# A change to a kernel

A Trainium2 kernel in raw Bass. Each change is traced through the code before it is run; then its result is given, and at the end why.

## The inputs

From the reference program:

~~~python
kernel_name = 'mk_sandwich_d1_jaxref_r4_3f0395'
_drawn_inputs = setup_inputs
def setup_inputs(seed: int=0):
    np.random.seed(seed)
    _w = jnp.asarray
    def _L0_attn_setup():
        import jax, jax.numpy as jnp
        import numpy as np
        D_MODEL = 256
        N_HEADS = 16
        D_HEAD = D_MODEL // N_HEADS
        SCALE = 1.0 / np.sqrt(D_HEAD).astype(np.float32)
        def _feature_map(x):
            return jax.nn.elu(x) + 1.0
        key = jax.random.key(seed)
        ks = jax.random.split(key, 7)
        b, s = (4, 512)
        w = 1.0 / np.sqrt(D_MODEL).astype(np.float32)
        return {'x': jax.random.normal(ks[0], (b, s, D_MODEL), dtype=jnp.float32), 'Wq': jax.random.normal(ks[1], (D_MODEL, D_MODEL), dtype=jnp.float32) * w, 'Wk': jax.random.normal(ks[2], (D_MODEL, D_MODEL), dtype=jnp.float32) * w, 'Wv': jax.random.normal(ks[3], (D_MODEL, D_MODEL), dtype=jnp.float32) * w, 'Wo': jax.random.normal(ks[4], (D_MODEL, D_MODEL), dtype=jnp.float32) * w, 'Wg': jax.random.normal(ks[5], (N_HEADS, D_MODEL), dtype=jnp.float32) * w, 'bg': jax.random.normal(ks[6], (N_HEADS,), dtype=jnp.float32) * 0.02}
    _L0_attn_in = _L0_attn_setup()
    def _L0_ffn_setup():
        import jax, jax.numpy as jnp
        import numpy as np
        EXPERTS = 8
        TOP_K = 2
        def swiglu(x, w1, w2, w3):
            h = x @ w1
            return h * jax.nn.sigmoid(h) * (x @ w2) @ w3
        key = jax.random.key(seed)
        ks = jax.random.split(key, 9)
        B, S, D = (4, 512, 256)
        H = 2 * D
        s = 0.02
        x = jax.random.normal(ks[0], (B, S, D), dtype=jnp.float32)
        gate_w = jax.random.normal(ks[1], (D, EXPERTS), dtype=jnp.float32) * s
        ew1 = jax.random.normal(ks[2], (EXPERTS, D, H), dtype=jnp.float32) * s
        ew2 = jax.random.normal(ks[3], (EXPERTS, D, H), dtype=jnp.float32) * s
        ew3 = jax.random.normal(ks[4], (EXPERTS, H, D), dtype=jnp.float32) * s
        sw1 = jax.random.normal(ks[5], (D, H), dtype=jnp.float32) * s
        sw2 = jax.random.normal(ks[6], (D, H), dtype=jnp.float32) * s
        sw3 = jax.random.normal(ks[7], (H, D), dtype=jnp.float32) * s
        return {'x': x, 'gate_w': gate_w, 'ew1': ew1, 'ew2': ew2, 'ew3': ew3, 'sw1': sw1, 'sw2': sw2, 'sw3': sw3}
    _L0_ffn_in = _L0_ffn_setup()
    _d = {'L0_attn_x': _L0_attn_in['x'], 'L0_attn_Wq': _L0_attn_in['Wq'], 'L0_attn_Wk': _L0_attn_in['Wk'], 'L0_attn_Wv': _L0_attn_in['Wv'], 'L0_attn_Wo': _L0_attn_in['Wo'], 'L0_attn_Wg': _L0_attn_in['Wg'], 'L0_attn_bg': _L0_attn_in['bg'], 'L0_ffn_gate_w': _L0_ffn_in['gate_w'], 'L0_ffn_ew1': _L0_ffn_in['ew1'], 'L0_ffn_ew2': _L0_ffn_in['ew2'], 'L0_ffn_ew3': _L0_ffn_in['ew3'], 'L0_ffn_sw1': _L0_ffn_in['sw1'], 'L0_ffn_sw2': _L0_ffn_in['sw2'], 'L0_ffn_sw3': _L0_ffn_in['sw3']}
    _x0 = _d['L0_attn_x']
    _d['L0_attn_x'] = jax.random.normal(jax.random.fold_in(jax.random.key(seed), 1), (2, 2048, 256), dtype=_x0.dtype)
    del _x0
    return _d
def setup_inputs(seed=0):
    import zlib
    import numpy as np
    out = dict(_drawn_inputs(seed))
    spreads = {}
    factors = {'L0_attn_bg': 2.829}
    for name, (base, spread) in spreads.items():
        noise = np.random.default_rng([zlib.crc32(name.encode()), seed]).standard_normal(out[name].shape)
        drawn = base * np.exp(spread * noise) if base else spread * noise
        out[name] = jnp.asarray(drawn.astype(out[name].dtype))
    for name, factor in factors.items():
        out[name] = (out[name] * factor).astype(out[name].dtype)
    return out
~~~

## The kernel

This version passes the check below. Parts that the changes do not touch are left out, as marked.

~~~python
from contextlib import ExitStack
import concourse.bass as bass
from concourse import mybir
ALU = mybir.AluOpType
ACT = mybir.ActivationFunctionType
F32 = mybir.dt.float32
F16 = mybir.dt.float16
BF16 = mybir.dt.bfloat16
U32 = mybir.dt.uint32
I32 = mybir.dt.int32
AX_X = mybir.AxisListType.X
RMAX = bass.bass_isa.ReduceOp.max
EPS = 1e-5
def sandwich_kernel(nc, x, Wq, Wk, Wv, Wo, Wg, bg, gate_w, ew1, ew2, ew3, sw1, sw2, sw3, out):
    P = 128
    B, SEQ, D = x.shape
# ... lines 17 to 21 left out
    GR = HEADS // GH
    C = SEQ // P
    TOK = B * SEQ
    E = gate_w.shape[1]
    TOPK = 2
    H = ew1.shape[2]
    HC = H // P
    NE = E + 1
    HEAD = 2
    GROUPS = ((0, 2), (2, 4), (4, 9))
    TS = 64
    NU = P // TS
# ... lines 34 to 39 left out
    PAIRS, SINGLES, SLOTS = 31, 9, 32
# ... lines 41 to 44 left out
    EARLY = 6
# ... lines 46 to 49 left out
    with ctx:
        def sem(name):
            return ctx.enter_context(nc.semaphore(name))
        def sb(name, shape, dt=F32):
            return ctx.enter_context(nc.sbuf_tensor(name, shape, dt))
# ... lines 55 to 57 left out
        out_by_step = out.rearrange("b (c p) d -> c p b d", p=P)
        bank = [ctx.enter_context(nc.psum_tensor(f"bank{n}", [P, 512], F32)) for n in range(8)]
        W = sb("W", [P, NE, 3, MW])
        W16 = W[:].rearrange("p e m n -> p (e m n)").bitcast(F16).rearrange(
            "p (e m s n) -> p e m s n", e=NE, m=3, s=2)
        ident = sb("ident", [P, P])
        half_neg = sb("half_neg", [P, 2])
        wmax = sb("wmax", [P, 2, NE])
        wpart2 = sb("wpart2", [P, NE - HEAD, 3])
        w_scale = sb("w_scale", [P, 3, NE])
        tab = sb("tab", [1, 2, 2 * SLOTS], I32)
        iota8 = sb("iota8", [P, E])
        away9 = sb("away9", [P, NE])
        capoff = sb("capoff", [P, E])
        rowid = sb("rowid", [P, 1])
        total = sb("total", [P, E])
        pad_row = sb("pad_row", [P, E], U32)
        zrow = sb("zrow", [P, DX])
# ... lines 76 to 82 stand in the diff
        s_init = sem("s_init")
        s_vinit = sem("s_vinit")
        dve_chain = sem("dve_chain")
        phase_a = ExitStack()
        def sa(name, shape, dt=F32):
# ... lines 88 to 95 left out
        A = GR * B
        BATCH = 4
        NB = BATCH * B
# ... lines 99 to 151 left out
        before = sa("before", [P, E, NB + 1], BF16)
        fresh = sa("fresh", [P, E, NB + 1], BF16)
        slot = sa("slot", [P, E, NB])
# ... lines 155 to 169 left out
        S = {n: sem(n) for n in names}
# ... lines 171 to 196 left out
        def settle(eng):
            eng.nop(nofuse=True)
# ... lines 199 to 202 left out
        def need(eng, sem, n):
            if n > 0:
                eng.wait_ge(sem, n)
# ... lines 206 to 226 left out
        def share_largest(eng, spread, n):
            first, end = GROUPS[n]
            eng.wait_ge(s_wmax, n + 1)
            eng.dma_start(largest_d[n][:, :], wmax[:, 0, first:end]).then_inc(s_wlargest, 16)
# ... lines 231 to 297 left out
        def scalar_a(act, first_units):
# ... lines 299 to 371 left out
            def values(s):
                need(act, S["v_done"], s + 1)
                need(act, S["PV_done"], B * (s - 1))
                for u in range(NU):
                    own = slice(u * TS, (u + 1) * TS)
# ... lines 377 to 420 left out
        def pool_a(pool):
            made = [0]
            def link(ins):
                made[0] += 1
                ins.then_inc(s_init, 1)
                pool.wait_ge(s_init, made[0])
# ... lines 427 to 462 left out
            def rstd(rs, sh, mv, n, s, stats, ready, used):
                need(pool, S[stats], B * (s + 1))
                need(pool, S[ready], 4 * s)
                settle(pool)
                pool.tensor_scalar(ve[:, n, :], mv[s % 2][:, :, 1], EPS, None, ALU.add).then_inc(S[ready], 1)
                pool.tensor_scalar(nm[:, n, :], mv[s % 2][:, :, 0], -1.0, None, ALU.mult).then_inc(S[ready], 1)
                need(pool, S[ready], 4 * s + 1)
                need(pool, S[used], B * (s - 1))
                pool.tensor_tensor(rs[s % 2][:, :], ve[:, n, :], half_neg[:, 0:B], ALU.pow).then_inc(S[ready], 1)
                need(pool, S[ready], 4 * s + 3)
                pool.tensor_tensor(sh[s % 2][:, :], nm[:, n, :], rs[s % 2][:, :], ALU.mult).then_inc(S[ready], 1)
# ... lines 474 to 516 left out
        def tensor_a(pe, first_units):
# ... lines 518 to 569 left out
            def scores(s, b):
# ... lines 571 to 573 left out
                for g in range(GR):
                    for u in range(NU):
                        own = slice(u * TS, (u + 1) * TS)
                        for w in range(2):
                            rows = slice(w * TS, (w + 1) * TS)
                            last = mm(pA[w][own, :].rearrange("p (c g t) -> p c g t", c=4, g=GR)[:, :, g, :],
# ... lines 580 to 582 left out
            def update(s):
                need(pe, S["kd_ready"], 2 * (s + 1))
                need(pe, S["v_ready"], NU * (s + 1))
                for b in range(B):
                    for g in range(GR):
                        for r in range(HP):
                            last = mm(pU[r * 32:(r + 1) * 32, 0:NU * A * 32]
# ... lines 590 to 594 left out
            def recall(s):
# ... lines 596 to 598 left out
                for u in range(NU):
                    need(pe, S["state_ready"], NU * s + u)
                    for b in range(B):
                        for g in range(GR):
                            col = (b * GR + g) * TS
                            for r in range(HP):
                                rows = slice(r * 32, (r + 1) * 32)
                                mm(pY[u][rows, col:col + TS], state[rows, (2 * s + u) % 4, b * GR + g, :],
                                   qg[s % 2][rows, u, b, g, :], start=(b == 0 and g == 0), stop=False,
                                   skip_group_check=True)
            def attend(s, b):
                for w in range(2):
                    need(pe, S["probs_ready"], 2 * B * s + 2 * b + w + 1)
                    need(pe, S["v_ready"], NU * (s + 1))
                    for g in range(GR):
                        col = (b * GR + g) * TS
                        for even in range(2):
                            for r in (2 * w, 2 * w + 1):
                                c = (r % 2) * 2 + even
                                lo = 0 if even else DH
                                for u in range(NU):
                                    own = slice(u * TS, (u + 1) * TS)
                                    last = mm(pY[u][r * 32:(r + 1) * 32, col:col + TS],
                                              vpu[s % 2][own, u, b, g * GH + 2 * r + even, lo:lo + 2 * DH],
                                              probs[own, b, w, c, g, :], start=False, stop=(even == 1),
                                              skip_group_check=True)
# ... lines 625 to 630 left out
            def project_o(s):
                need(pe, S["yT_ready"], NU * (s + 1))
                need(pe, S["ln_ready"], B * s)
                for b in range(B):
                    for g in range(GR):
                        last = mm(pY[b][:, 0:D], yT[s % 2][:, b * GR + g, :], wT[:, 3, g, :],
                                  start=(g == 0), stop=(g == GR - 1))
                last.then_inc(S["o_done"], 1)
            def turn_xn2(s):
# ... lines 640 to 642 left out
                for k in range(KC):
                    for b in range(B):
                        last = nc.tensor.transpose(X1[:, (k * B + b) * P:(k * B + b + 1) * P],
                                                   xn2[s % XB][:, b, k * P:(k + 1) * P], ident[:, :])
                last.then_inc(S["xn2T_done"], 1)
            def route(s):
# ... lines 649 to 651 left out
                for b in range(B):
                    for k in range(KC):
                        last = mm(X0[:, b * E:(b + 1) * E], xn2T[:, k, b * P:(b + 1) * P], gw[:, k, :],
# ... lines 655 to 682 left out
        def scales(link, dve, spread, n):
            V = nc.vector
            first, end = GROUPS[n]
# ... lines 686 to 695 left out
        def vector_a(dve, first_units):
# ... lines 697 to 820 left out
            def choose(q):
                steps = slice(q * BATCH, (q + 1) * BATCH)
# ... lines 823 to 829 left out
                V.tensor_tensor(oh[:, :, :, :].rearrange("p n k e -> p (n k) e"),
                                iota8[:, :].unsqueeze(1).broadcast_to([P, NB * TOPK, E]),
                                choice_all[:, steps, :].rearrange("p c n -> p (c n)").unsqueeze(2)
                                .broadcast_to([P, NB * TOPK, E]), ALU.is_equal).then_inc(rt, 1)
# ... lines 834 to 837 left out
                V.tensor_tensor(chosen[:, :, 1:NB + 1], oh[:, :, 0, :].rearrange("p n e -> p e n"),
                                oh[:, :, 1, :].rearrange("p n e -> p e n"), ALU.add).then_inc(rt, 1)
                need(dve, rt, 7 * q + 5)
                V.tensor_tensor_scan(free2(before[:, :, :]), free2(fresh[:, :, :]), free2(chosen[:, :, :]), 0.0,
                                     ALU.mult, ALU.add).then_inc(S["chosen_ready"], 1)
            def place_rows(q):
                steps = slice(q * BATCH, (q + 1) * BATCH)
                need(dve, S["prefix_done"], q + 1)
                V.tensor_tensor(slot[:, :, :], X0[:, 64:64 + NB * E].rearrange("p (e n) -> p e n", n=NB),
                                capoff[:, :].unsqueeze(2).broadcast_to([P, E, NB]), ALU.add).then_inc(S["slot_ready"], 1)
                need(dve, S["slot_ready"], q + 1)
                V.tensor_tensor(oh[:, :, :, :], oh[:, :, :, :],
                                slot[:, :, :].rearrange("p e n -> p n e").unsqueeze(2)
                                .broadcast_to([P, NB, TOPK, E]), ALU.mult).then_inc(rt, 1)
                need(dve, rt, 7 * q + 6)
                V.tensor_reduce(place_all[:, steps, :].rearrange("p c n -> p (c n)"),
                                oh[:, :, :, :].rearrange("p n k e -> p (n k) e"), AX_X, ALU.add).then_inc(rt, 1)
                need(dve, rt, 7 * q + 7)
                V.tensor_copy(posi[:, steps, :], place_all[:, steps, :]).then_inc(S["pos_ready"], 1)
            n = [0]
            def link(ins):
                n[0] += 1
                ins.then_inc(dve_chain, 1)
                dve.wait_ge(dve_chain, n[0])
# ... lines 862 to 866 left out
            def largest_of_parts():
                dve.wait_ge(s_wpart, 3 * HEAD)
                V.tensor_reduce(wmax[:, 0, 0:HEAD], wpart[:, :, :], AX_X, ALU.max).then_inc(s_wmax, 1)
# ... lines 870 to 915 left out
            V.tensor_copy(total[:, :], X1[:, 0:E]).then_inc(s_counted, 1)
# ... lines 917 to 927 left out
        tb = sc("tb", [1, 3, 2 * SLOTS])
        tg = sc("tg", [1, 3, 2 * SLOTS, E])
# ... lines 930 to 939 left out
        gh = [[sc(f"gh{n}_{m}", [P, 512], F16) for m in range(2)] for n in range(2)]
        gl = [[sc(f"gl{n}_{m}", [P, 512], F16) for m in range(2)] for n in range(2)]
# ... lines 942 to 947 left out
        MIXED = 4
        cmb = wtmp_p[:, :, :].rearrange("p m n -> p (m n)")[:, 0:MIXED * B * D]\
            .rearrange("p (c b d) -> p c b d", c=MIXED, b=B)
        lnc = [sc(f"lnc{n}", [P, B, D]) for n in range(2)]
        lnc += [wtmp_p[:, :, :].rearrange("p m n -> p (m n)")[:, (MIXED + n) * B * D:(MIXED + n + 1) * B * D]
                .rearrange("p (b d) -> p b d", b=B) for n in range(1)]
        LN = len(lnc)
        stc = [sc(f"stc{n}", [P, B, 6]) for n in range(2)]
        mvc = [sc(f"mvc{n}", [P, B, 2]) for n in range(2)]
        vec = [sc(f"vec{n}", [P, B]) for n in range(2)]
        rsc = [sc(f"rsc{n}", [P, B]) for n in range(2)]
        shiftc = [sc(f"shiftc{n}", [P, B]) for n in range(2)]
        pH1, pH2, pYB, pT = (bank[0], bank[4]), (bank[1], bank[7]), bank[2:4], bank[5:7]
        namesB = ("late_chain pool_split xtT_done xh_ready xl_ready h1_done h2_done"
                  " ggT_done silu_ready gg_ready gh_ready gl_ready y_done yo_ready tag_ready second_ready dest_ready wrow_ready").split()
        T = {n: sem("b_" + n) for n in namesB}
# ... lines 964 to 967 left out
        U = {n: sem("c_" + n) for n in namesC}
        x1_loaded = sem("x1_loaded")
        ya_loaded = [sem(f"ya_loaded{n}") for n in range(2)]
        out_stored = [sem(f"out_stored{n}") for n in range(LN)]
        last_stored = sem("last_stored")
# ... lines 973 to 980 left out
        shared = [Unit("shared", c, 2) for c in range(C)]
# ... lines 982 to 984 left out
        NUNIT, T0 = len(units), EARLY + len(routed)
# ... lines 986 to 992 left out
        for q, t in enumerate(shared):
            t.q = q
        tile_unit = {t.j + r: t for t in routed for r in range(t.tiles)}
        def rows_upto(u):
            return sum(t.tiles if t.routed else 1 for t in units[:u + 1])
        def tags_upto(q):
            return sum(4 + t.tiles for t in routed[:q + 1])
        def halves_upto(u):
            return units[u].half0 + units[u].halves if u >= 0 else 0
        def unit_at(u):
            return units[u] if 0 <= u < NUNIT else None
# ... lines 1004 to 1015 stand in the diff
        PLAIN = (C - 2, C - 1)
        x1_of = {k: xt[k % 2][:, :, 0:D] for k in PLAIN}
        def from_bank(c):
            return order[c] > EARLY
        def sums_upto(c):
            return sum(1 if from_bank(k) else 2 for k in range(c + 1))
        def bank_sums_upto(c):
            return sum(from_bank(k) for k in range(c + 1))
        def entry(eng, row, t, least, most):
            at = (t.kind == "single") * SLOTS + t.n
            return eng.value_load(tab[0:1, row, at:at + 1], min_val=least, max_val=most)
        def expert_of(eng, t):
            if not t.routed:
                return bass.ds(0, 1)
            if t.q == 0:
                eng.wait_ge(s_tab, 1)
            return bass.ds(entry(eng, 0, t, 1, E), 1)
# ... lines 1033 to 1041 left out
        def sync_b(sp):
            def load(t):
                if t.routed:
                    if t.q == 0:
                        for s in range(C - XB, C):
                            need_dma(sp, scattered, s, B * TOPK)
                        sp.wait_ge(s_padded, 16 * E)
# ... lines 1049 to 1058 left out
                else:
                    need_dma(sp, xT_stored, t.n)
                    if t.q >= 2:
                        sp.wait_ge(T["xl_ready"], shared[t.q - 2].u + 1)
                    sp.dma_start(xsT[t.q % 2][:, :], xT_d[t.n]).then_inc(xsT_loaded[t.q % 2], 16)
            def load_rows(c):
# ... lines 1065 to 1067 left out
                need(sp, U["mix1"], sums_upto(c - 2))
                sp.dma_start(ya[c % 2].rearrange("p b k d -> p b (k d)"), yt_by_step[order[c]]).then_inc(ya_loaded[c % 2], 16)
            def load_x1():
                for n in range(2):
                    sp.wait_ge(x1_stored[n], 16 * C // 2)
                sp.wait_ge(T["xtT_done"], len(routed))
                sp.wait_ge(T["wrow_ready"], len(routed))
# ... lines 1075 to 1082 stand in the diff
                    row = sp.value_load(pad_row[0:1, e:e + 1], min_val=0, max_val=ZERO - P)
                    sp.dma_start(xs_d[bass.ds(row, P), :], zrow[:, :]).then_inc(s_padded, 16)
            sp.wait_ge(S["v_done"], C)
            load(units[0])
            load(units[1])
            yield
            for u in range(ENDS):
# ... lines 1090 to 1096 left out
                    load_rows(c)
                if u == T0 + 2:
                    load_x1()
            for c in PLAIN:
# ... lines 1101 to 1107 stand in the diff
            pe.wait_ge(S["probs_ready"], 2 * B * C)
            pe.wait_ge(S["um_ready"], C)
            pe.wait_ge(S["kd_ready"], 2 * C)
            pe.wait_ge(S["kT_ready"], C)
            def turn_x(t):
# ... lines 1113 to 1115 left out
                for k in range(KC):
                    for r in range(t.tiles):
                        last = nc.tensor.transpose(pT[t.q % 2][:, (k * t.tiles + r) * P:(k * t.tiles + r + 1) * P],
                                                   xt[t.q % 2][:, r, k * P:(k + 1) * P], ident[:, :])
                last.then_inc(T["xtT_done"], 1)
            def hidden(t, e, h):
                n = t.half0 + h
                R = t.rows
                x_h, x_l = (a[t.u % 2][:, 0:KC * R].rearrange("p (k r) -> p k r", k=KC) for a in (xh, xl))
                pe.wait_ge(T["xl_ready"], t.u + 1)
                for m, dst, done in ((0, pH1, "h1_done"), (1, pH2, "h2_done")):
                    bank_free(n, m)
                    for i in range(t.blocks):
                        c = h * t.blocks + i
                        for k in range(KC):
                            at = k * H + c * P
                            for s, a in ((0, x_h), (0, x_l), (1, x_h)):
                                last = mm(dst[n % 2][:, i * R:(i + 1) * R], W16[:, e, m, s, at:at + P], a[:, k, :],
                                          start=(k == 0 and s == 0 and a is x_h), stop=(k == KC - 1 and s == 1))
                    last.then_inc(T[done], 1)
# ... lines 1136 to 1142 left out
            def hidden_rows(t, e, m):
# ... lines 1144 to 1148 left out
                for k in range(KC):
                    for s, a in ((0, x_h), (1, x_h), (0, x_l)):
                        last = mm(dst[n % 2][:, :], a[:, k, :], W16[:, e, m, s, k * H:(k + 1) * H],
                                  start=(k == 0 and s == 0 and a is x_h), stop=(k == KC - 1 and a is x_l))
                last.then_inc(T["h1_done" if m == 0 else "h2_done"], 1)
            def turn_gated(t):
                n = t.half0
                pe.wait_ge(T["gg_ready"], n + 1)
                for c in range(HC):
                    last = nc.tensor.transpose(pH1[n % 2][:, c * P:(c + 1) * P], gg[n % 2][:, c * P:(c + 1) * P],
                                               ident[:, :])
                last.then_inc(T["ggT_done"], 1)
            def project(t, e):
                if t.u >= 2 and t.u - 2 <= T0:
                    pe.wait_ge(T["yo_ready"], rows_upto(t.u - 2))
                elif t.u >= 2:
# ... lines 1165 to 1179 stand in the diff
            hidden(one, e_of[0], 0)
            hidden(one, e_of[0], 1)
            hidden(two, e_of[1], 0)
            yield
# ... lines 1184 to 1186 left out
            project(one, e_of.pop(0))
# ... lines 1188 to 1222 left out
        def scalar_b(act):
# ... lines 1224 to 1238 left out
            def high_x(t):
                R = KC * t.rows
# ... lines 1241 to 1252 left out
            def weights_of_rows(t, e):
                x, done = xt[t.q % 2], tags_upto(t.q - 1)
                far, own, part = chosen2[:, 0, 0:t.tiles], chosen2[:, 1, 0:t.tiles], chosen2[:, 2, 0:t.tiles]
                act.wait_ge(T["tag_ready"], done + 2)
                need(act, T["wrow_ready"], t.q)
                act.activation(far, tag[:, t.j:t.j + t.tiles, 1], ACT.Abs).then_inc(T["tag_ready"], 1)
                act.wait_ge(T["tag_ready"], done + 3)
                act.activation(own, far, ACT.Relu, scale=-1.0, bias=1.0).then_inc(T["tag_ready"], 1)
                act.wait_ge(T["tag_ready"], done + 4)
                for r in range(t.tiles):
                    act.activation(part[:, r:r + 1], x[:, r, D + 3:D + 4], ACT.Identity, scale=own[:, r:r + 1],
                                   bias=x[:, r, D + 2:D + 3]).then_inc(T["tag_ready"], 1)
# ... lines 1265 to 1267 left out
            def rows_out(t, e):
                act.wait_ge(T["y_done"], t.u + 1)
# ... lines 1270 to 1276 left out
                if t.routed:
                    act.wait_ge(T["wrow_ready"], t.q + 1)
                    for r in range(t.tiles):
                        act.activation(ysh[:, ETILES + (t.j + r) % RING, :], pYB[t.u % 2][:, r * D:(r + 1) * D], ACT.Copy,
                                       scale=wrow[:, t.j + r:t.j + r + 1]).then_inc(T["yo_ready"], 1)
                else:
# ... lines 1283 to 1291 stand in the diff
            matrices = iter([(e, m) for e in range(HEAD + AHEAD, NE) for m in range(3)])
            def load_matrices():
                e, m = next(matrices, (None, None))
                if e is not None:
# ... lines 1296 to 1359 left out
        def vector_b(dve):
            V = nc.vector
            n = [0]
            def link(ins):
                n[0] += 1
                ins.then_inc(T["late_chain"], 1)
                dve.wait_ge(T["late_chain"], n[0])
            A_, M_ = ALU.add, ALU.mult
            zero = te[:, 13, :]
            tiles, pairs, cum = te[:, 0, :], te[:, 1, :], te[:, 2, :]
            used, single = te[:, 4, :], te[:, 5, :]
            ends, starts, rows = (te[:, 6, :], te[:, 7, :]), (te[:, 8, :], te[:, 9, :]), (te[:, 10, :], te[:, 11, :])
            def tiles_of_experts():
# ... lines 1373 to 1380 left out
                link(V.tensor_tensor(te[:, 3, :], cum, pairs, ALU.subtract))
                link(V.tensor_scalar(te[:, 3, :], te[:, 3, :], -1.0, float(PAIRS), M_, A_))
                link(V.scalar_tensor_tensor(used, te[:, 3, :], 0.0, pairs, ALU.max, ALU.min))
                link(V.scalar_tensor_tensor(single, used, -2.0, tiles, M_, A_))
            def rows_of_experts():
                for k, count in enumerate((used, single)):
                    link(V.tensor_tensor_scan(ends[k], count, zero, 0.0, A_, A_))
                    link(V.tensor_tensor(starts[k], ends[k], count, ALU.subtract))
                link(V.scalar_tensor_tensor(rows[0], starts[0], -float(R2), capoff[:, :], M_, A_))
                link(V.scalar_tensor_tensor(te[:, 12, :], used, float(R2), capoff[:, :], M_, A_))
                link(V.scalar_tensor_tensor(rows[1], starts[1], -float(P), te[:, 12, :], M_, A_))
# ... lines 1392 to 1409 stand in the diff
                link(V.tensor_tensor(tb[:, 0, :], tb[:, 0, :], shift, ALU.mult))
                V.scalar_tensor_tensor(tab[:, 1, :], tb[:, 0, :], float(ZERO), tb[:, 1, :], ALU.add, ALU.add)\
                 .then_inc(s_tab, 1)
            def largest_of(e, m):
                if m == 0:
                    dve.wait_ge(s_w[e], 16 * 3)
                link(V.tensor_reduce(wpart2[:, e - HEAD, m:m + 1], W[:, e, m].unsqueeze(1), AX_X, ALU.max,
                                     apply_absolute_value=True))
            def largest_of_group(n):
                first, end = GROUPS[n]
                V.tensor_reduce(wmax[:, 0, first:end], wpart2[:, first - HEAD:end - HEAD, :], AX_X, ALU.max)\
                 .then_inc(s_wmax, 1)
            pieces = [(e, m) for e in range(HEAD, NE) for m in range(3)]
            first_group = 3 * (GROUPS[1][1] - GROUPS[1][0])
            rest = pieces[first_group:]
            assert first_group == 6
            def beside(u, gap):
                turn, n = 3 * (u - 1) + gap - 1, 2 * (u - 4) + gap // 2
                if turn < 3:
                    largest_of(*pieces[2 * turn])
                    largest_of(*pieces[2 * turn + 1])
                    if turn == 2:
                        largest_of_group(1)
                elif turn == 3:
# ... lines 1434 to 1443 stand in the diff
                elif u == SHARE[1] + 1 and gap == 1:
                    scales(link, dve, spread_b[1], 2)
                elif gap != 1 and n < len(rest):
                    largest_of(*rest[n])
# ... lines 1448 to 1450 left out
            def add_rows(c):
                dve.wait_ge(U["mix1"], sums_upto(c))
                if from_bank(c):
                    a, t = cmb[:, c % MIXED].rearrange("p b d -> p (b d)"), shared[order[c]]
                    dve.wait_ge(T["y_done"], t.u + 1)
                    V.scalar_tensor_tensor(a, pYB[t.u % 2][:, :], w_scale[:, 2, 0:1], a, ALU.mult, ALU.add)\
                     .then_inc(U["mix2"], 1)
            def add_residual(c):
                need(dve, x1_loaded, 32)
                for b in range(B):
                    dve.wait_ge(U["lnc_ready"], B * c + b + 1)
                    V.tensor_tensor(lnc[c % LN][:, b, :], lnc[c % LN][:, b, :], x1_of[c][:, b, :], ALU.add)\
                     .then_inc(U["sum_ready"], 1)
            def stats_of(c):
                for b in range(B):
                    if from_bank(c):
                        dve.wait_ge(U["mix2"], bank_sums_upto(c))
                    V.bn_stats(stc[c % 2][:, b, :], cmb[:, c % MIXED, b, :]).then_inc(U["stat1"], 1)
            def spread_of(c):
                z = c % 2
                need(dve, U["shift_ready"], c - 1)
                for b in range(B):
                    dve.wait_ge(U["stat1"], B * c + b + 1)
                    settle(dve)
                    V.bn_aggr(mvc[z][:, b, :], stc[z][:, b, :]).then_inc(U["stats_ready"], 1)
# ... lines 1476 to 1481 stand in the diff
                need(dve, U["lnc_ready"], B * (c - 1))
                V.scalar_tensor_tensor(shiftc[z][:, :], mvc[z][:, :, 0], -1.0, rsc[z][:, :],
                                       ALU.mult, ALU.mult).then_inc(U["shift_ready"], 1)
            def low_g(t, h):
                n = t.half0 + h
                dve.wait_ge(T["gh_ready"], n + 1)
                need(dve, T["y_done"], t.u - 1)
                V.tensor_tensor(gl[t.u % 2][h][:, :], (pH1 if t.kind == "single" else pH2)[n % 2][:, :],
                                gh[t.u % 2][h][:, :], ALU.subtract).then_inc(T["gl_ready"], 1)
# ... lines 1491 to 1499 left out
            def low_x(t):
                R = KC * t.rows
                dve.wait_ge(T["xh_ready"], t.u + 1)
                need(dve, T["h2_done"], halves_upto(t.u - 2))
                V.tensor_tensor(xl[t.u % 2][:, 0:R], (pT if t.routed else xsT)[t.q % 2][:, 0:R],
                                xh[t.u % 2][:, 0:R], ALU.subtract).then_inc(T["xl_ready"], 1)
# ... lines 1506 to 1522 left out
            gated(two, 1, e_of[1])
            low_g(two, 1)
            beside(1, 2)
            waiting = None
# ... lines 1527 to 1532 stand in the diff
                    low_g(prev, 0)
                if waiting is not None:
                    shift(waiting)
                beside(u, 0)
# ... lines 1537 to 1565 stand in the diff
            def split(e):
                done = 11 * (e - HEAD)
                pool.wait_ge(experts_split, e - 1)
                for m in range(3):
                    pool.tensor_scalar(wtmp_p[:, m, :], W[:, e, m], w_scale[:, 1, e:e + 1], 1.0,
                                       ALU.mult, ALU.mult).then_inc(T["pool_split"], 1)
                for m in range(3):
                    pool.wait_ge(T["pool_split"], done + 3 + m)
                    settle(pool)
                    pool.tensor_copy(W16[:, e, m, 0, :], wtmp_p[:, m, :]).then_inc(T["pool_split"], 1)
                for m in range(3):
                    pool.wait_ge(T["pool_split"], done + 4 + m)
                    for k in range(2):
                        half = slice(k * MW // 2, (k + 1) * MW // 2)
                        last = m == 2 and k == 1
                        if last:
                            pool.wait_ge(T["pool_split"], done + 11)
                        pool.tensor_tensor(W16[:, e, m, 1, half], wtmp_p[:, m, half], W16[:, e, m, 0, half],
                                           ALU.subtract).then_inc(experts_split if last else T["pool_split"], 1)
            def scatter(j):
# ... lines 1586 to 1590 left out
                pool.tensor_scalar(dest[:, j:j + 1], tag[:, j, 0:1], spare[:, j % LANES:j % LANES + 1], second[:, :],
                                   ALU.min, ALU.add).then_inc(T["dest_ready"], 1)
# ... lines 1593 to 1611 left out
        def pool_c(pool):
            def add_first(c):
                need_dma(pool, ya_loaded, c)
                need(pool, U["lnc_ready"], B * (c - MIXED + 1))
                pool.tensor_tensor(cmb[:, c % MIXED], ya[c % 2][:, :, 0, :], ya[c % 2][:, :, 1, :], ALU.add)\
                    .then_inc(U["mix1"], 1)
                if not from_bank(c):
                    t = shared[order[c]]
                    pool.wait_ge(U["mix1"], sums_upto(c) - 1)
                    pool.wait_ge(T["yo_ready"], rows_upto(t.u))
                    pool.tensor_tensor(cmb[:, c % MIXED], cmb[:, c % MIXED], ysh[:, B * t.n:B * (t.n + 1), :], ALU.add)\
                        .then_inc(U["mix1"], 1)
            def rstd(c):
                pool.wait_ge(U["vare"], c + 1)
                need(pool, U["lnc_ready"], B * (c - 1))
                pool.tensor_tensor(rsc[c % 2][:, :], vec[c % 2][:, :], half_neg[:, 0:B], ALU.pow)\
                    .then_inc(U["rstd_ready"], 1)
            def finish(c):
                pool.wait_ge(U["lnc_ready"], B * (c + 1))
                pool.dma_start(out_by_step[order[c]], lnc[c % LN][:, :, :], accum_op=ALU.add)\
# ... lines 1632 to 1643 stand in the diff
                pass
        with nc.Block() as block:
            @block.sync
            def _(sp):
# ... lines 1648 to 1690 left out
~~~

## The check

Each version is built for the chip and then run in the instruction-level simulator with its race detector on. The run must end, and the outputs must be finite and agree with the reference within bounds. A version can fail by a data race, a semaphore race, a deadlock, NaN or inf, wrong values, a read of memory that it has not written, or a refusal by the build. The simulator fills memory that was never written with NaN and refuses most reads of bytes that still belong to an earlier tile.

## Change 1, to the kernel above

~~~diff
--- before.py
+++ after.py
@@ -76,7 +76,7 @@
         spare = sb("spare", [P, LANES])
         slot_f = sb("slot_f", [1, SLOTS])
         shift_f = sb("shift_f", [1, 2, SLOTS])
-        te = sb("te", [P, 14, E])
+        te = sb("te", [P, 16, E])
         te_i = sb("te_i", [P, E], I32)
         wpart = sb("wpart", [P, HEAD, 3])
         s_w = [sem(f"s_w_loaded{e}") for e in range(NE)]
@@ -1004,12 +1004,12 @@
         def projected(u):
             return [t for t, lag in ((unit_at(u - 2), 2), (unit_at(u - 1), 1))
                     if t is not None and lag == (2 if t.kind == "single" and t.u < T0 - 1 else 1)]
-        MIX0, ENDS = T0 + 3, NUNIT + 2
+        MIX0, ENDS = T0 + 2, NUNIT + 2
         straight = {t.u + 2: t.n for t in shared[EARLY + 1:]}
         kept = list(range(EARLY + 1))
         order, mixes = [], {}
         for u in range(MIX0, ENDS):
-            steps = ([kept.pop(0)] if kept and u < ENDS - 2 else []) + [straight[u]]
+            steps = ([straight[u]] if u in straight else []) + ([kept.pop(0)] if kept else [])
             mixes[u] = list(range(len(order), len(order) + len(steps)))
             order += steps
         assert sorted(order) == list(range(C)) and not kept
@@ -1075,8 +1075,9 @@
                 for c in PLAIN:
                     sp.dma_start(x1_of[c], out_by_step[order[c]]).then_inc(x1_loaded, 16)
             def store_rows(c):
-                sp.wait_ge(U["sum_ready"], B * (c - PLAIN[0] + 1))
-                sp.dma_start(out_by_step[order[c]], lnc[c % LN][:, :, :]).then_inc(last_stored, 16)
+                for b in range(B):
+                    sp.wait_ge(U["sum_ready"], B * (c - PLAIN[0]) + b + 1)
+                    sp.dma_start(out_by_step[order[c]][:, b, :], lnc[c % LN][:, b, :]).then_inc(last_stored, 16)
             def pad_experts():
                 sp.wait_ge(s_pad, 1)
                 for e in range(E):
@@ -1101,7 +1102,7 @@
                 store_rows(c)
             for n in range(LN):
                 sp.wait_ge(out_stored[n], 16 * len(range(n, PLAIN[0], LN)))
-            sp.wait_ge(last_stored, 16 * len(PLAIN))
+            sp.wait_ge(last_stored, 16 * B * len(PLAIN))
         def tensor_b(pe):
             mm = nc.tensor.matmul
             pe.wait_ge(w_low, 3)
@@ -1165,15 +1166,18 @@
                     pe.wait_ge(U["mix2"], bank_sums_upto(order.index(units[t.u - 2].n)))
                 for h in range(t.halves):
                     pe.wait_ge(T["gl_ready"], t.half0 + h + 1)
-                    for i in range(t.blocks):
+                    by_rows = t.u == NUNIT - 1 and h == t.halves - 1
+                    pieces = [(i, r) for i in range(t.blocks) for r in range(t.tiles)]
+                    for i, r in sorted(pieces, key=lambda p: p[::-1]) if by_rows else pieces:
                         c = h * t.blocks + i
-                        for r in range(t.tiles):
-                            for a, s in ((gh, 0), (gh, 1), (gl, 0)):
-                                g = a[t.u % 2][h].rearrange("p (i r t) -> p i r t", i=t.blocks, r=t.tiles)
-                                last = mm(pYB[t.u % 2][:, r * D:(r + 1) * D], g[:, i, r, :],
-                                          W16[:, e, 2, s, c * D:(c + 1) * D],
-                                          start=(c == 0 and r == 0 and a is gh and s == 0),
-                                          stop=(c == HC - 1 and a is gl), skip_group_check=True)
+                        for a, s in ((gh, 0), (gh, 1), (gl, 0)):
+                            g = a[t.u % 2][h].rearrange("p (i r t) -> p i r t", i=t.blocks, r=t.tiles)
+                            last = mm(pYB[t.u % 2][:, r * D:(r + 1) * D], g[:, i, r, :],
+                                      W16[:, e, 2, s, c * D:(c + 1) * D],
+                                      start=(c == 0 and r == 0 and a is gh and s == 0),
+                                      stop=(c == HC - 1 and a is gl), skip_group_check=True)
+                        if by_rows and i == t.blocks - 1 and r < t.tiles - 1:
+                            last.then_inc(T["y_done"], 1)
                 last.then_inc(T["y_done"], 1)
             one, two = units[0:2]
             e_of = {u: expert_of(pe, units[u]) for u in range(2)}
@@ -1283,9 +1287,9 @@
                     act.activation(ysh[:, B * t.n:B * (t.n + 1), :].rearrange("p r d -> p (r d)"), pYB[t.u % 2][:, :],
                                    ACT.Copy, scale=w_scale[:, 2, e]).then_inc(T["yo_ready"], 1)
             def normalise_rows(c):
-                act.wait_ge(U["shift_ready"], c + 1)
                 need_dma(act, out_stored, c - LN)
                 for b in range(B):
+                    act.wait_ge(U["shift_ready"], c + 1 + (b if c == C - 1 else 0))
                     act.activation(lnc[c % LN][:, b, :], cmb[:, c % MIXED, b, :], ACT.Identity,
                                    bias=shiftc[c % 2][:, b:b + 1], scale=rsc[c % 2][:, b:b + 1])\
                        .then_inc(U["lnc_ready"], 1)
@@ -1392,18 +1396,22 @@
             def by_slot(a):
                 return a.unsqueeze(2).broadcast_to([1, 2, SLOTS, E])
             slot = slot_f[:, :].unsqueeze(1).unsqueeze(3).broadcast_to([1, 2, SLOTS, E])
-            own, work = (tg[:, k].rearrange("p (k n) e -> p k n e", k=2) for k in (0, 1))
-            def owners_of_slots():
-                link(V.tensor_tensor(own, slot, by_slot(te[0:1, 8:10, :]), ALU.is_ge))
-                link(V.tensor_tensor(work, slot, by_slot(te[0:1, 6:8, :]), ALU.is_ge))
-                link(V.tensor_tensor(tg[:, 0], tg[:, 0], tg[:, 1], ALU.subtract))
-                link(V.tensor_reduce(tb[:, 0, :], tg[:, 0], AX_X, ALU.add))
+            passed, work = (tg[:, k].rearrange("p (k n) e -> p k n e", k=2) for k in (0, 1))
+            all_passed = tg[:, 0, :, E - 1]
+            def steps_of_rows():
+                link(V.tensor_scalar(te[:, 14:16, :], te[:, 10:12, :], -1.0, None, M_))
+                link(V.tensor_tensor(te[:, 14:16, 0:E - 1], te[:, 10:12, 1:E], te[:, 10:12, 0:E - 1], ALU.subtract))
             def experts_of_slots():
-                link(V.tensor_tensor(work, own, by_slot(te[0:1, 10:12, :]), ALU.mult))
+                link(V.tensor_tensor(passed, slot, by_slot(te[0:1, 6:8, :]), ALU.is_ge))
+                link(V.tensor_reduce(tb[:, 2, :], tg[:, 0], AX_X, ALU.add))
+                link(V.scalar_tensor_tensor(tb[:, 2, :], all_passed, -float(E), tb[:, 2, :], M_, A_))
+                link(V.tensor_scalar(tb[:, 0, :], all_passed, -1.0, 1.0, M_, A_))
+            def first_rows_of_slots():
+                first = te[0:1, 10:12, 0:1].broadcast_to([1, 2, SLOTS])
+                link(V.tensor_tensor(work, passed, by_slot(te[0:1, 14:16, :]), ALU.mult))
                 link(V.tensor_reduce(tb[:, 1, :], tg[:, 1], AX_X, ALU.add))
-                link(V.tensor_tensor(tg[:, 2], tg[:, 0], iota8[0:1, :].unsqueeze(1).broadcast_to([1, 2 * SLOTS, E]),
-                                     ALU.mult))
-                link(V.tensor_reduce(tb[:, 2, :], tg[:, 2], AX_X, ALU.add))
+                link(V.tensor_tensor(tb[:, 1, :].rearrange("p (k n) -> p k n", k=2),
+                                     tb[:, 1, :].rearrange("p (k n) -> p k n", k=2), first, A_))
             def rows_of_slots():
                 shift = shift_f[:, :, :].rearrange("p k n -> p (k n)")
                 link(V.tensor_scalar(tab[:, 0, :], tb[:, 2, :], 1.0, None, ALU.add))
@@ -1434,10 +1442,11 @@
                     tiles_of_experts()
                 elif turn == 4:
                     rows_of_experts()
+                    steps_of_rows()
                 elif turn == 5:
-                    owners_of_slots()
+                    experts_of_slots()
                 elif turn == 6:
-                    experts_of_slots()
+                    first_rows_of_slots()
                 elif turn == 7:
                     rows_of_slots()
                     scales(link, dve, spread_b[0], 1)
@@ -1476,6 +1485,29 @@
                 dve.wait_ge(U["stats_ready"], B * c + B)
                 need(dve, U["rstd_ready"], c - 1)
                 V.tensor_scalar(vec[z][:, :], mvc[z][:, :, 1], EPS, None, ALU.add).then_inc(U["vare"], 1)
+            def spread_by_rows(c):
+                z, t = c % 2, shared[order[c]]
+                dve.wait_ge(U["mix1"], sums_upto(c))
+                need(dve, U["shift_ready"], c - 1)
+                need(dve, U["rstd_ready"], c - 1)
+                for b in range(B):
+                    a = cmb[:, c % MIXED, b, :]
+                    dve.wait_ge(T["y_done"], t.u + 1 + b)
+                    V.scalar_tensor_tensor(a, pYB[t.u % 2][:, b * D:(b + 1) * D], w_scale[:, 2, 0:1], a,
+                                           ALU.mult, ALU.add).then_inc(U["mix2"], 1)
+                    dve.wait_ge(U["mix2"], bank_sums_upto(c) + b)
+                    V.bn_stats(stc[z][:, b, :], a).then_inc(U["stat1"], 1)
+                    dve.wait_ge(U["stat1"], B * c + b + 1)
+                    settle(dve)
+                    V.bn_aggr(mvc[z][:, b, :], stc[z][:, b, :]).then_inc(U["stats_ready"], 1)
+                    dve.wait_ge(U["stats_ready"], B * c + b + 1)
+                    V.tensor_scalar(vec[z][:, b:b + 1], mvc[z][:, b, 1:2], EPS, None, ALU.add).then_inc(U["vare"], 1)
+            def shift_rows(c, b):
+                z = c % 2
+                dve.wait_ge(U["rstd_ready"], c + 1 + b)
+                need(dve, U["lnc_ready"], B * (c - 1))
+                V.scalar_tensor_tensor(shiftc[z][:, b:b + 1], mvc[z][:, b, 0:1], -1.0, rsc[z][:, b:b + 1],
+                                       ALU.mult, ALU.mult).then_inc(U["shift_ready"], 1)
             def shift(c):
                 z = c % 2
                 dve.wait_ge(U["rstd_ready"], c + 1)
@@ -1527,6 +1559,8 @@
             for u in range(2, ENDS):
                 t, prev, following = unit_at(u), unit_at(u - 1), unit_at(u + 1)
                 steps = mixes.get(u, ())
+                banked = [c for c in steps if from_bank(c)]
+                evicted = [c for c in steps if not from_bank(c)]
                 if following is not None:
                     low_x(following)
                 if prev is not None and prev.kind == "single":
@@ -1537,29 +1571,31 @@
                 if t is not None:
                     e = expert_of(dve, t)
                     gated(t, 0, e)
-                if steps:
-                    add_rows(steps[0])
-                    stats_of(steps[0])
+                for c in banked if u < ENDS - 1 else ():
+                    add_rows(c)
+                    stats_of(c)
                 if t is not None and t.halves == 2:
                     low_g(t, 0)
                 beside(u, 1)
-                if steps:
-                    spread_of(steps[0])
+                for c in banked if u < ENDS - 1 else ():
+                    spread_of(c)
                 if t is not None and t.halves == 2:
                     gated(t, 1, e)
-                if len(steps) == 2:
-                    add_rows(steps[1])
-                    stats_of(steps[1])
+                for c in evicted:
+                    add_rows(c)
+                    stats_of(c)
                 if t is not None and t.halves == 2:
                     low_g(t, 1)
                 if len(steps) == 2:
-                    shift(steps[0])
-                    spread_of(steps[1])
+                    shift(banked[0])
+                for c in evicted:
+                    spread_of(c)
                 waiting = steps[-1] if steps else None
                 beside(u, 2)
-                if u == ENDS - 1:
-                    add_residual(PLAIN[0])
-            shift(C - 1)
+            spread_by_rows(C - 1)
+            shift_rows(C - 1, 0)
+            add_residual(PLAIN[0])
+            shift_rows(C - 1, 1)
             add_residual(PLAIN[1])
         def pool_b(pool):
             BETWEEN = 2
@@ -1632,12 +1668,18 @@
                     .then_inc(out_stored[c % LN], 16)
             pool.wait_ge(experts_split, E)
             for c in range(C):
-                add_first(c)
+                if c < C - 1:
+                    add_first(c)
                 if c > 0:
                     rstd(c - 1)
+                if c == C - 2:
+                    add_first(C - 1)
                 if c > 1:
                     finish(c - 2)
-            rstd(C - 1)
+            for b in range(B):
+                pool.wait_ge(U["vare"], C + b)
+                pool.tensor_tensor(rsc[(C - 1) % 2][:, b:b + 1], vec[(C - 1) % 2][:, b:b + 1], half_neg[:, 0:1], ALU.pow)\
+                    .then_inc(U["rstd_ready"], 1)
         phase_b.close()
         def finish(late):
             for _ in late:
~~~

### Trace

**Step 1. The hunks in order.**
- H1: `te` grows from 14 to 16 rows.
- H2: `MIX0 = T0 + 2`; each step list is the straight chunk, then a kept chunk; touches `order`, `mixes`.
- H3: `store_rows` stores per `b`, waits on `sum_ready`, increments `last_stored`.
- H4: the final `last_stored` wait becomes `16 * B * len(PLAIN)`.
- H5: `project` sorts the last half of the last unit by row tile and adds a `y_done` increment; bank `pYB`.
- H6: `normalise_rows` waits on `shift_ready` per `b`.
- H7, H8: the slot table is rebuilt from `passed` and `te[:, 14:16]`; `tb`, `tg`; turns 4 to 6 of `beside`.
- H9: new `spread_by_rows`, `shift_rows`; `cmb`, `pYB`, `stc`, `mvc`, `vec`, `shiftc`; `y_done`, `mix2`, `stat1`, `stats_ready`, `vare`, `rstd_ready`, `shift_ready`.
- H10: the vector loop is split into `banked` and `evicted`, with a new tail.
- H11: `add_first(C - 1)` moves up on Pool; the last `rstd` goes per `b`.

**Step 2. Constants.** B = 2, SEQ = 2048, D = 256, C = 16, E = 8, EARLY = 6, LN = 3, MIXED = 4, PLAIN = (14, 15). The lines that build `units` are left out. With `T0 = EARLY + len(routed)` as the unit of `shared[6]`, `shared[k]` has u = T0 + k − 6, NUNIT = T0 + 10 and ENDS = T0 + 12. The passing code agrees: `straight[u]` exists from T0 + 3, the old MIX0, and the 7 steps T0 + 3 to T0 + 9 empty `kept`. A shared unit has tiles = 2, matching `pYB[..][:, :]` as 512 fp32 = B·D.

**Step 3. H2, the new order.** u = T0 + 2 gives [0]; T0 + 3 gives [7, 1]; and so on to T0 + 8 with [12, 6]; T0 + 9, 10, 11 give [13], [14], [15]. order = 0, 7, 1, 8, 2, 9, 3, 10, 4, 11, 5, 12, 6, 13, 14, 15, so the assertion holds. Banked c: 1, 3, 5, 7, 9, 11, 13, 14, 15, and `bank_sums_upto(15)` = 9.

**Step 4. H10, order of increments.** In a two-step turn the banked c comes before the evicted c + 1, so `stats_of`, `spread_of` and `shift` still run in rising c. At T0 + 2, c = 0 is evicted and is shifted through `waiting` at T0 + 3, ahead of `shift(1)`. At u = ENDS − 1, `shift(waiting)` handles 14 and the banked loops are skipped. Counts before the tail: `mix2` 8, `stat1` 30, `stats_ready` 30, `vare` 15, `shift_ready` 15. Chunk 0 needs `mix1` from `pool_c` one unit earlier than before; the Pool and Sync schedules that decide this are left out.

**Step 5. H5, accumulation flags.** In the last unit's second half the pieces run (i, r = 0) for all i, then (i, r = 1). `start` is true only at c = 0, r = 0, in half 0, which keeps its order. The Trainium skill, PSUM — Partial Sum Buffer, allows one `first_mm` per bank with disjoint columns, so the sums are unchanged. `y_done` reaches NUNIT on the last matmul of r = 0 and NUNIT + 1 on the last of r = 1. Lower waits on `y_done` keep their meaning.

**Step 6. H5 with H9, the bank.** For c = 15, t = `shared[15]`, t.u = NUNIT − 1. At b = 0:
- `dve.wait_ge(T["y_done"], t.u + 1 + b)` waits for NUNIT, the increment from `if by_rows and i == t.blocks - 1 and r < t.tiles - 1`.
- `V.scalar_tensor_tensor(a, pYB[t.u % 2][:, b * D:(b + 1) * D], ...)` reads columns 0:256, bytes 0 to 1023 of each partition's bank.
- The next PE instructions are the r = 1 matmuls into `pYB[t.u % 2][:, r * D:(r + 1) * D]`, columns 256:512, bytes 1024 to 2047.

`pYB = bank[2:4]` and each bank is `[P, 512]` F32, one 2 KiB bank, so both accesses fall in one bank on all 128 partitions. Does a wait order the r = 1 matmuls against this read? Between the r = 0 and r = 1 pieces the PE loop has no `wait_ge`. The wait on `mix2` at the head of `project` covers unit t.u − 2 only. The vector side waits for NUNIT + 1 only at b = 1. The other waits before the read are `mix1` ≥ `sums_upto(15)` = 23, `shift_ready` ≥ 14 and `rstd_ready` ≥ 14; these come from Pool and Vector work on chunks up to 15's gathered rows and carry no printed dependence on the last matmul. The Trainium skill, PSUM — Partial Sum Buffer, states that a TensorE write and a VectorE read in one bank and quadrant collide even at disjoint columns, with a `PSUM_COLLISION` error and wrong reads, and that PSUM is guarded by bank, not by address. The read of columns 0:256 is unordered with the writes to 256:512: a bank conflict.

**Step 7. Is there an indirect order?** In turn ENDS − 1 the vector queue runs `shift(14)` and `beside` before the tail. `shift(14)` waits on `rstd_ready` ≥ 15, which Pool gives after `vare` ≥ 15; chunk 14 needs `y_done` ≥ NUNIT − 1. None of these follows the final increment, so step 6 stands.

**Step 8. Tail counts, H9, H11, H6.**
- b = 0: `mix2` becomes 9, wait 9 + 0; `stat1` 31, wait 31; `stats_ready` 31; `vare` 16. b = 1: 10, 32, 32, 17.
- Pool waits `vare` ≥ 16, then 17, and raises `rstd_ready` to 16, 17; `shift_rows` waits for 16 and 17.
- `rsc[1]` was last read by `normalise_rows(13)`; Pool's `finish(13)` waits `lnc_ready` ≥ 28 before the new writes.
- ScalarE waits `shift_ready` ≥ 16, then 17. Its read of `cmb` is behind `mix2` through the stats chain.
- Vector order is `shift_rows(15, 0)`, `add_residual(14)` (needs `lnc_ready` 29, 30, from `shift_ready` 15), `shift_rows(15, 1)`, `add_residual(15)`. No cycle forms.
- `add_first(15)` needs `lnc_ready` ≥ 24 and follows `rstd(13)`; `mix1` stays in rising c.

These counts agree.

**Step 9. H3, H4.** Waits on `sum_ready` are 1, 2 for c = 14 and 3, 4 for c = 15, each after the add of that `b`. Four DMAs give 64, and the only wait is for the full 64. `out_by_step[order[c]][:, b, :]` is [128, 256], like the source.

**Step 10. H1, H7, H8.** `steps_of_rows` writes all of `te[:, 14:16, :]` as −rows, then columns 0:7 as differences, each through `link`, after `rows_of_experts`. For a slot owned by expert k, `passed` is 1 for e < k, so its sum is k, and rows[0] plus the differences gives rows[k]. For an unused slot all 8 are passed: `tb[:, 2]` = 8 − 8 = 0, `tb[:, 0]` = 0, and `tb[:, 1]` = rows[0] + (rows[7] − rows[0]) − rows[7] = 0, as before. All operands start at partition 0 in SBUF, and `te` grows by 64 bytes per partition.

**Step 11. Forecast.** The counts, the flags and the table arithmetic close. The one fault on the printed lines is step 6: the b = 0 read of `pYB[(NUNIT - 1) % 2]` is unordered with TensorE's r = 1 writes to the same bank, on every schedule. An earlier deadlock from the new MIX0 depends on lines left out and ranks lower. The version is expected to fail with a PSUM bank conflict, a data race.

Verdict before the run: it fails with a data race (chance of passing: 7 in 100).

### Result

The version failed with a data race.

~~~text
PsumBankConflict: PSUM bank conflict (core 0): DVE READ(bank3) and the earlier PE WRITE(bank3) both use PSUM bank 3, partitions 0-31, and nothing orders them: the earlier instruction is PE instruction #6431 and engine DVE is only synchronized with PE instructions through #6425.
Prior Instruction I-27075 :  PE Matmult out=[dt.float32@bank3_set+256:[[512, 128], [1, 256]]] in=[dt.float16@W_set+4864:[[55296, 128], [1, 256]], dt.float16@gl1_1_set+384:[[512, 128], [1, 128]]] start_tensor_calc=False stop_tensor_calc=True tile_size=(128, 128) tile_position=(0, 0)  update:S[b_y_done]++1
Current Instruction I-10700 : DVE TensorScalarPtr wait:S[b_y_done]>=56 out=[dt.float32@wtmp_p_set+1536:[[3072, 128], [1, 256]]] in=[dt.float32@bank3_set:[[512, 128], [1, 256]], dt.float32@w_scale_set+18:[[27, 128], [1, 1]], dt.float32@wtmp_p_set+1536:[[3072, 128], [1, 256]]] op0=AluOpType.mult reverse0=False op1=AluOpType.add reverse1=False apply_transpose=False is_tensor_scalar_addr=False is_scalar_tensor_tensor=True is_tensor_tensor_scan=False negate_second_output=False  update:S[c_mix2]++1
~~~

## Trying a fix

Step 6 found this: the read waiting for `b_y_done` ≥ 56 is the b = 0 add on bank3; DVE is ordered through PE #6425, while #6431 writes columns 256:512. The last unit's second row tile needs its own bank; `pT[0]` is likely idle by then.

~~~diff
--- before.py
+++ after.py
@@ -1002,4 +1002,6 @@
         def unit_at(u):
             return units[u] if 0 <= u < NUNIT else None
+        def y_bank(t, r):
+            return pT[0] if t.u == NUNIT - 1 and r > 0 else pYB[t.u % 2]
         def projected(u):
             return [t for t, lag in ((unit_at(u - 2), 2), (unit_at(u - 1), 1))
@@ -1173,7 +1175,7 @@
                         for a, s in ((gh, 0), (gh, 1), (gl, 0)):
                             g = a[t.u % 2][h].rearrange("p (i r t) -> p i r t", i=t.blocks, r=t.tiles)
-                            last = mm(pYB[t.u % 2][:, r * D:(r + 1) * D], g[:, i, r, :],
+                            last = mm(y_bank(t, r)[:, r * D:(r + 1) * D], g[:, i, r, :],
                                       W16[:, e, 2, s, c * D:(c + 1) * D],
-                                      start=(c == 0 and r == 0 and a is gh and s == 0),
+                                      start=(c == 0 and (r == 0 or t.u == NUNIT - 1) and a is gh and s == 0),
                                       stop=(c == HC - 1 and a is gl), skip_group_check=True)
                         if by_rows and i == t.blocks - 1 and r < t.tiles - 1:
@@ -1494,5 +1496,5 @@
                     a = cmb[:, c % MIXED, b, :]
                     dve.wait_ge(T["y_done"], t.u + 1 + b)
-                    V.scalar_tensor_tensor(a, pYB[t.u % 2][:, b * D:(b + 1) * D], w_scale[:, 2, 0:1], a,
+                    V.scalar_tensor_tensor(a, y_bank(t, b)[:, b * D:(b + 1) * D], w_scale[:, 2, 0:1], a,
                                            ALU.mult, ALU.add).then_inc(U["mix2"], 1)
                     dve.wait_ge(U["mix2"], bank_sums_upto(c) + b)
~~~

The b = 0 add reads bank 3 after its last write, and r = 1 accumulates in bank 5 under its own start flag, read only after `y_done` reaches 57. No count changes. Earlier reads of `pT` by `low_x` precede later `xl_ready` waits on PE. The risk is a left-out late use of bank 5, or a fault in the tail that the stop hid. A pass is likely. Chance of passing: 84 in 100.

The patched version passed the check.

The pass bears out the patch in the simulator; the patched version was not run on a chip. It cures the fault: row 1 of the last unit goes to `pT[0]` for writer and reader alike, and the early `y_done` increment and its overlap stay. It gives up only that bank's freedom at the end. That bank 5 was idle rested partly on left-out lines; the run met no conflict there.

## Why change 1 failed

The deciding rule comes from the Trainium skill, PSUM — Partial Sum Buffer: TensorE and VectorE in one bank and quadrant at once collide even at disjoint columns, so waits have to order the read with every write to that bank and quadrant, not just with the writes to the columns read. Before the change, `add_rows` was safe because the unit's single `y_done` increment followed all its matmuls.

On a chip (not run), an overlap in time would raise `PSUM_COLLISION` and could corrupt the read.

The trace in hindsight. Step 6 decided it, and its account holds.

Step 2 inferred the unit numbering, because the lines that set it are left out. The message fits it: NUNIT = 56, and `wtmp_p_set+1536` is `cmb` slot 15 % 4 = 3, at 3 × 512. Steps 4 and 7 rested partly on left-out Pool, Sync and `beside` lines.

The doubt in steps 4 and 11 about a deadlock from the new `MIX0` is settled for the simulator, since the patched version keeps `MIX0 = T0 + 2` and passes. No second fault showed.

To carry over. When a change adds an earlier semaphore increment so that VectorE or ScalarE can read part of a matmul result, check whether the matmuls after that increment still write the same PSUM bank and quadrant. Disjoint columns do not make it safe. Either the two parts lie in different banks or quadrants, or a wait orders them: the read waits for those matmuls, or those matmuls wait for the read.
